# A change to a kernel

A Trainium2 kernel in raw Bass. Each change is traced through the code before it is run; then its result is given, and at the end why.

## The inputs

From the reference program:

~~~python
kernel_name = 'mk_perceiver_d2_seqx_r4_526a19'
~~~

The reference program's inputs, by name, type and shape:

~~~text
x: float32 [16, 64, 256]
ctx_1024: float32 [16, 256, 256]
fside_BxSxS2_0: float32 [16, 64, 256]
mask_BxSxS2_ik1: int32 [16, 64, 256]
L0_xattn_wq_k: float32 [256, 256]
L0_xattn_wq_b: float32 [256]
L0_xattn_wk_k: float32 [256, 256]
L0_xattn_wk_b: float32 [256]
L0_xattn_wv_k: float32 [256, 256]
L0_xattn_wv_b: float32 [256]
L0_xattn_wo_k: float32 [256, 256]
L0_xattn_wo_b: float32 [256]
L0_attn_Wq: float32 [256, 256]
L0_attn_bq: float32 [256]
L0_attn_Wk: float32 [256, 256]
L0_attn_bk: float32 [256]
L0_attn_Wv: float32 [256, 256]
L0_attn_bv: float32 [256]
L0_attn_Wr: float32 [256, 512]
L0_attn_br: float32 [512]
L0_attn_Wo: float32 [256, 256]
L0_attn_bo: float32 [256]
L0_ffn_gate_w: float32 [8, 256]
L0_ffn_gate_b: float32 [8]
L0_ffn_expert_w: float32 [8, 256, 256]
L0_ffn_expert_b: float32 [8, 256]
L1_xattn_W_q: float32 [256, 256]
L1_xattn_b_q: float32 [256]
L1_xattn_W_k: float32 [256, 256]
L1_xattn_b_k: float32 [256]
L1_xattn_W_v: float32 [256, 256]
L1_xattn_b_v: float32 [256]
L1_xattn_W_o: float32 [256, 256]
L1_xattn_b_o: float32 [256]
L1_attn_a_params: float32 [128]
L1_attn_B_w: float32 [256, 256]
L1_attn_C_w: float32 [256, 256]
L1_attn_D: float32 [256]
L1_ffn_norm1_w: float32 [256]
L1_ffn_Wq: float32 [256, 256]
L1_ffn_Wk: float32 [256, 64]
L1_ffn_Wv: float32 [256, 64]
L1_ffn_Wo: float32 [256, 256]
L1_ffn_norm2_w: float32 [256]
L1_ffn_router_w: float32 [256, 8]
L1_ffn_router_b: float32 [8]
L1_ffn_W1: float32 [8, 256, 1024]
L1_ffn_b1: float32 [8, 1024]
L1_ffn_W2: float32 [8, 256, 1024]
L1_ffn_b2: float32 [8, 1024]
L1_ffn_W3: float32 [8, 1024, 256]
L1_ffn_b3: float32 [8, 256]
~~~

## The kernel

This version passes the check below. Parts that the changes do not touch are left out, as marked.

~~~python
from contextlib import ExitStack
import numpy as np
import concourse.bass as bass
from concourse import mybir
F32 = mybir.dt.float32
F16 = mybir.dt.float16
I32 = mybir.dt.int32
U32 = mybir.dt.uint32
ALU = mybir.AluOpType
ACT = mybir.ActivationFunctionType
AX = mybir.AxisListType
P = 128
SEQS, SEQ, D = 16, 64, 256
KEYS = 256
TOKENS = SEQS * SEQ
TILES = TOKENS // P
DC = D // P
HEADS, DH = 16, 16
PAIRS = HEADS // 2
ROT = 32
EXPERTS = 8
FF = 1024
FT = FF // P
# ... lines 24 to 27 left out
BIG = 3.0e38
# ... lines 29 to 45 left out
        self.sem, self.base = sem, base
def hold(eng, signal, n):
    if isinstance(n, int) and n <= 0:
        return
    eng.wait_ge(signal.sem, n + (signal.base + CREDIT))
def at_most(n, top):
    return min(n, top) if isinstance(n, int) else n
def skewed(eng, n, lag, step, unroll=2):
    peeled = max(-(-lag // unroll), 1)
    for k in range(peeled * unroll):
        step(k, k % unroll, k // unroll)
    with eng.Fori(peeled, n // unroll) as h:
        for s in range(unroll):
            step(unroll * h + s, s, h)
    for k in range(n, n + lag):
        step(k, k % unroll, k // unroll)
def live(k, lag, n):
    return 0 <= k - lag < n if isinstance(k, int) else True
class Chain:
    def __init__(self, eng, sem):
        self.eng, self.sem, self.n = eng, sem, 0
    def link(self, ins):
        ins.then_inc(self.sem, 1)
        self.n += 1
        self.eng.wait_ge(self.sem, self.n)
    def mark(self, ins):
        ins.then_inc(self.sem, 1)
        self.n += 1
    def join(self):
        self.eng.wait_ge(self.sem, self.n)
    def restart(self):
        if self.n:
            self.join()
            self.eng.sem_clear(self.sem)
            self.n = 0
def build(nc, t, upto=9):
    ctx = ExitStack()
    with ctx:
        def sb(name, cols, dt=F32):
            return ctx.enter_context(nc.sbuf_tensor(name, [P, cols], dt))
        def sem(name):
            return ctx.enter_context(nc.semaphore(name))
        W = {}
        early = sb("early", sum(sum(PACKS[pack].values()) for pack in EARLY))
        taken = 0
        for pack, fields in PACKS.items():
# ... lines 92 to 97 left out
            W[pack] = {"whole": whole}
            at = 0
            for name, cols in fields.items():
                W[pack][name] = whole[:, at:at + cols]
                at += cols
        def kc(ap, n):
            return ap.rearrange("p (c n) -> p c n", n=n)
        ident = W["const"]["ident"]
        x = sb("x", TILES * D)
        xn_all = sb("xn_all", TILES * D)
        xt_all = sb("xt_all", DC * TOKENS)
        XT = xt_all[:, :].rearrange("p (c n) -> p c n", c=DC)
        xn = sb("xn", D)
        stat6 = sb("stat6", 6)
# ... lines 112 to 117 stand in the diff
        pt = sb("pt", 2 * PAIRS * 2 * P)
        ctx_t = sb("ctx_t", 2 * DC * KEYS)
        gp = sb("gp", 2 * KEYS)
        mask_i = sb("mask_i", 2 * KEYS, I32)
# ... lines 122 to 146 left out
        topi = sb("topi", TILES * 8, U32)
        topf = sb("topf", TILES * 8)
        hot = sb("hot", TILES * EXPERTS)
        hot2 = sb("hot2", TILES * EXPERTS)
# ... lines 151 to 159 stand in the diff
        rowR = sb("rowR", P)
        rowI = sb("rowI", P)
        rot = sb("rot", 2 * D)
        rot2 = sb("rot2", 2 * D)
# ... lines 164 to 171 left out
        def part_of(both, part):
            n = both.shape[1] // 2
            return both[:, part * n:(part + 1) * n]
        xt_split = xn_all[:, :].bitcast(F16)
# ... lines 176 to 178 left out
        ps = ctx.enter_context(nc.psum_tensor("ps", [P, 8 * 512], F32))
        S = ps[:, 0:2048]
        AB = ps[:, 2048:3072]
# ... lines 182 to 203 left out
        G = {
# ... lines 205 to 210 left out
            "ssm": signals(each(TILES, "x_copied v_projected rotated summed modulated projected biased resid stats "
                                       "rstd normed")),
            "rope": signals(each(TILES, "squared rstd roped turned xt")),
            "la": signals({**inner_counts, **each(TILES, "squared summed_up")}),
# ... lines 215 to 217 left out
        loads = {"first": ["x", "const"], "xa0": ["xa0"], "sa": ["sa"], "ffn": ["ffn"], "ssm": ["four", "ssm"],
                 "late": ["xa1", "la", "moe"]}
        load_sems = {name: sem(f"loaded_{name}") for name in loads}
        loaded = {a: (load_sems[name], 16 * len(of)) for name, of in loads.items() for a in of}
        ctx_loaded = [sem(f"ctx_loaded{s}") for s in range(2)]
        mask_loaded = [sem(f"mask_loaded{s}") for s in range(2)]
        def ctx_count(st, h):
            return 16 * (h + 1) + (16 * (SEQS // 2) if st == "xa1" else 0)
        w_loaded = [sem(f"w_loaded{s}") for s in range(2)]
        dve_chain, pool_chain = sem("dve_chain"), sem("pool_chain")
# ... lines 228 to 233 stand in the diff
        def tile(ap, h):
            return ap[:, bass.ts(h, D)]
        XA = ["xa0", "xa1"]
        PREV = {"xa0": "ln", "sa": "xa0", "ffn": "sa", "xa1": "ffn", "ssm": "xa1", "rope": "ssm", "la": "rope"}
        ORDER = ["ln", "xa0", "sa", "ffn", "xa1", "ssm", "rope", "la", "moe"]
        RUN = ORDER[:upto]
        @block.sync
        def _(sp):
            for counter, _ in shared.values():
                sp.sem_inc(counter, CREDIT)
            sp.dma_start(x[:, :], t["x"]).then_inc(loaded["x"][0], 16)
            for name in ("const", "xa0", "sa", "ffn", "four", "ssm"):
                sp.dma_start(W[name]["whole"], t[name]).then_inc(loaded[name][0], 16)
            def load_context(st, b, s):
                hold(sp, G[st]["v_projected"], b - 1)
                sp.sem_inc(sp_passed, 1)
# ... lines 250 to 252 left out
            def load_mask(b, s):
                hold(sp, G["xa0"]["weighted"], 4 * (b - 1))
                sp.sem_inc(sp_passed, 1)
                hold(sp, G["xa0"]["negated"], b - 1)
                sp.sem_inc(sp_passed, 1)
# ... lines 258 to 270 left out
            for name in ("xa1", "la", "moe"):
                sp.dma_start(W[name]["whole"], t[name]).then_inc(loaded[name][0], 16)
# ... lines 273 to 294 left out
        def _(pe):
            pe.wait_ge(*loaded["const"])
# ... lines 297 to 322 left out
            def cross(st):
# ... lines 324 to 326 left out
                pe.wait_ge(*loaded[st])
# ... lines 328 to 425 left out
            def inner(st, rows):
# ... lines 427 to 430 left out
                pe.wait_ge(*loaded[st])
# ... lines 432 to 495 left out
                skewed(pe, TILES, 4, step)
            def choose(w, base):
                for c in range(CHUNKS):
                    for k in range(DC):
                        last = pe.matmul(S[0:EXPERTS, c * 512:(c + 1) * 512], kc(w, 8)[:, k, :],
                                         XT[:, k, c * 512:(c + 1) * 512], start=k == 0, stop=k == DC - 1)
                last.then_inc(prep_mm, 1)
                pe.wait_ge(prep_dve, base)
                for i in range(TILES):
                    last = pe.transpose(S[:, 1024 + i * 8:1024 + (i + 1) * 8], gateT[0:8, i * P:(i + 1) * P],
                                        ident[0:8, 0:8])
                last.then_inc(prep_mm, 1)
            if "xa0" in RUN:
                cross("xa0")
            if "sa" in RUN:
                inner("sa", SA_ROWS)
            if "ffn" in RUN:
                g, w = G["ffn"], W["ffn"]
                pe.wait_ge(*loaded["ffn"])
# ... lines 515 to 521 stand in the diff
                        e, hh = n // 2, n % 2
                        hold(pe, g["relued"], 16 * i + n - 3)
                        o = (n % 4) * 512
                        for k in range(DC):
                            last = pe.matmul(S[:, o:o + P], we[:, k, e, hh * P:(hh + 1) * P],
# ... lines 527 to 536 left out
                pe.wait_ge(prep_dve, 3)
# ... lines 538 to 543 left out
                        hold(pe, g["xt"], k - 1)
                        turn_rows(g, k - 1)
                skewed(pe, TILES, 1, step)
            if "xa1" in RUN:
# ... lines 548 to 568 stand in the diff
                def project(i, s):
                    hold(pe, g["x_copied"], i + 1)
                    hold(pe, g["rotated"], i)
                    for k in range(DC):
                        last = pe.matmul(AB[:, 0:D], xs[:, s * D + k * P:s * D + (k + 1) * P], kc(wb[:, :], D)[:, k, :],
                                         start=k == 0, stop=k == DC - 1)
                    last.then_inc(g["v_projected"].sem, 1)
                def sum_over_time(i, s):
                    hold(pe, g["rotated"], i + 1)
                    hold(pe, g["modulated"], i)
                    for c in range(DC):
                        last = pe.matmul(S[:, c * P:(c + 1) * P], rot[:, s * D + c * P:s * D + (c + 1) * P],
                                         W["const"]["tri"], start=True, stop=True)
                    last.then_inc(g["summed"].sem, 1)
                def out(i, s):
                    hold(pe, g["modulated"], i + 1)
                    hold(pe, g["resid"], i)
                    for c in range(DC):
                        last = pe.matmul(M[:, 256:512], rot2[:, s * D + c * P:s * D + (c + 1) * P],
                                         kc(cg[:, :], D)[:, c, :], start=c == 0, stop=c == DC - 1)
# ... lines 589 to 608 left out
            if "moe" in RUN:
                g, w = G["moe"], W["moe"]
                pe.wait_ge(*loaded["moe"])
                hold(pe, G["la"]["xt"], TILES)
                choose(w["router_w"], 6)
                pe.wait_ge(prep_dve, 7)
                for i in range(TILES):
                    pe.transpose(S[0:8, i * P:(i + 1) * P], comb[:, i * 8:(i + 1) * 8], ident).then_inc(prep_mm, 1)
                pe.wait_ge(prep_dve, 8)
                for i in range(TILES):
                    if i >= 2:
                        pe.wait_ge(prep_dve, 9 + i - 2)
                    o = (i % 2) * 512
                    pe.matmul(AB[:, o:o + D], combT[0:8, i * P:(i + 1) * P], w["b3"][0:8, :],
                              start=True, stop=True).then_inc(prep_mm, 1)
                pe.wait_ge(prep_dve, 9 + TILES)
# ... lines 625 to 658 left out
        def _(act):
# ... lines 660 to 664 left out
            def copy_turned(g, h):
                hold(act, g["turned"], h + 1)
                act.activation(XT[:, :, bass.ts(h, P)], C[:, 0:256].rearrange("p (c n) -> p c n", c=DC), ACT.Copy)\
                   .then_inc(g["xt"].sem, 1)
            skewed(act, TILES, 0, lambda k, s, h: copy_turned(G["ln"], k))
            def cross(st):
                g, w = G[st], W[st]
                act.wait_ge(*loaded[st])
# ... lines 673 to 679 left out
                def copy_values(b, s):
                    hold(act, g["v_summed"], b + 1)
                    act.activation(v_part(0, s), vsum[:, :], ACT.Copy).then_inc(g["v_hi"].sem, 1)
                def copy_probs(b, s, chunks):
                    for c in chunks:
                        hold(act, g["p_turned"], 4 * b + c + 1)
                        act.activation(p_part(0, s)[:, c * 512:(c + 1) * 512],
                                       AB[:, (c % 2) * 512:(c % 2 + 1) * 512], ACT.Copy).then_inc(g["pt_hi"].sem, 1)
                def exps(b, s):
                    for n in range(PAIRS):
                        hold(act, g["masked"], 8 * b + n + 1)
                        p = probs[:, s * 2048 + n * KEYS:s * 2048 + (n + 1) * KEYS]
                        act.activation(p, p, ACT.Exp, bias=mx[:, s * HEADS + n:s * HEADS + n + 1], scale=-1.0,
                                       accum_out=ssum[:, s * HEADS + n:s * HEADS + n + 1])\
                           .then_inc(g["powered"].sem, 1)
                def plain_exps(b, s):
                    hold(act, g["maxima"], 2 * b + 2)
                    for n in range(PAIRS):
                        o = (n % 4) * 512 + (n // 4) * KEYS
                        last = act.activation(probs[:, s * 2048 + n * KEYS:s * 2048 + (n + 1) * KEYS], S[:, o:o + KEYS],
                                              ACT.Exp, bias=mx[:, s * HEADS + n:s * HEADS + n + 1],
                                              accum_out=ssum[:, s * HEADS + n:s * HEADS + n + 1])
# ... lines 702 to 717 left out
            def inner(st, width, scale):
                g = G[st]
                def exps(i, s):
                    hold(act, g["maxima"], i + 1)
                    for n in range(HEADS):
                        p = probs[:, s * 2048 + n * SEQ:s * 2048 + (n + 1) * SEQ]
                        last = act.activation(p, p if st == "la" else S[:, n * SEQ:(n + 1) * SEQ], ACT.Exp, scale=scale,
                                              bias=mx[:, s * HEADS + n:s * HEADS + n + 1],
                                              accum_out=ssum[:, s * HEADS + n:s * HEADS + n + 1])
                    last.then_inc(g["exped"].sem, 1)
                def step(k, s, h):
                    if live(k, 1, TILES):
                        hold(act, g["v_summed"], k)
                        act.activation(v_part(0, 1 - s)[:, 0:D], vsum[:, 0:D], ACT.Copy).then_inc(g["v_hi"].sem, 1)
# ... lines 732 to 735 left out
                    if live(k, 0, TILES):
                        hold(act, g["qk_summed"], k + 1)
                        act.activation(k_part(0, s)[0:width], scratch[0:width, :], ACT.Copy)\
                           .then_inc(g["qk_hi"].sem, 1)
                    if live(k, 3, TILES) and st == "la":
                        hold(act, g["resid"], k - 2)
                        hold(act, g["rstd"], k - 3)
                        act.activation(junk[:, :], tile(xn_all, k - 3), ACT.Square, scale=D ** -0.5,
                                       accum_out=mv[:, 0:1]).then_inc(g["squared"].sem, 1)
                    if live(k, 2, TILES):
                        hold(act, g["p_turned"], k - 1)
                        act.activation(p_part(0, s)[:, 0:1024], AB[:, :], ACT.Copy).then_inc(g["pt_hi"].sem, 1)
                    if live(k, 1, TILES):
                        exps(k - 1, 1 - s)
                skewed(act, TILES, 4, step)
            if "xa0" in RUN:
                cross("xa0")
            if "sa" in RUN:
# ... lines 754 to 759 stand in the diff
                        hold(act, g["expert"], 16 * i + n + 1)
                        if n < 2:
                            out = acc[:, s * D + n * P:s * D + (n + 1) * P]
                        else:
                            hold(act, g["added"], 14 * i + max(n - 5, 0))
                            out = relu[:, (n % 4) * P:(n % 4 + 1) * P]
                        act.activation(out, S[:, (n % 4) * 512:(n % 4) * 512 + P], ACT.Relu, bias=bec[:, n:n + 1],
                                       scale=counts[:, n // 2:n // 2 + 1]).then_inc(g["relued"].sem, 1)
                def step(k, s, h):
                    if live(k, 0, TILES):
                        relus(k, s)
                    if live(k, 1, TILES):
                        copy_turned(g, k - 1)
                skewed(act, TILES, 1, step)
            if "xa1" in RUN:
                cross("xa1")
# ... lines 776 to 789 stand in the diff
                g, w = G["moe"], W["moe"]
                act.wait_ge(prep_dve, 6)
                act.wait_ge(made, 5)
                act.activation(wgt[:, 8:16], wgt[:, 0:8], ACT.Exp).then_inc(prep_act, 1)
                hold(act, G["la"]["summed_up"], TILES)
                act.activation(part_of(xt_split, 0), xt_all[:, :], ACT.Copy).then_inc(prep_act, 1)
                def step(k, u, h):
# ... lines 797 to 803 left out
                    for f in range(FT):
                        if split:
                            r = slice(f * 512, (f + 1) * 512)
                            act.activation(part_of(w12[s], 0)[:, r], w12_in[:, r], ACT.Copy).then_inc(g["w12_hi"].sem, 1)
                        if gates:
                            hold(act, g["hidden"], 8 * m + f + 1)
                            hold(act, g["gated"], 8 * m + f - 1)
                            act.sem_inc(act_passed, 1)
                            act.activation(gated[:, (f % 2) * CHUNK:(f % 2 + 1) * CHUNK],
                                           S[:, (f % 2) * 1024:(f % 2) * 1024 + 512], ACT.Silu,
                                           bias=w["b1"][:, bass.ds(e * FT + f, 1)]).then_inc(g["silued"].sem, 1)
                skewed(act, CHUNKS * EXPERTS, 1, step, unroll=4)
        @block.gpsimd
        def _(pool):
            chain = Chain(pool, pool_chain)
            for i, value in enumerate((-0.5, LN_EPS, RMS_EPS)):
# ... lines 820 to 829 stand in the diff
                inverse_root(g, h, 1, mv[:, 1:2], "stats", "rstd")
            def add_bias(g, h, bias, ready):
                hold(pool, ready, h + 1)
                pool.tensor_tensor(tile(x, h), tile(x, h), bias, ALU.add).then_inc(g["biased"].sem, 1)
            def ln_step(k, s, h):
                root_of_variance(G["ln"], k)
                chain.restart()
            skewed(pool, TILES, 0, ln_step)
            def split_values(g, i, s, cols):
                hold(pool, g["v_hi"], i + 1)
                pool.tensor_tensor(v_part(1, s)[:, 0:cols], vsum[:, 0:cols], v_part(0, s)[:, 0:cols], ALU.subtract)\
                    .then_inc(g["v_lo"].sem, 1)
            def cross(st):
                g, w, prev = G[st], W[st], G[PREV[st]]
                pool.wait_ge(*loaded[st])
                def negate_mask(b, s, h):
                    pool.wait_ge(mask_loaded[s], 64 * (h + 1))
                    hold(pool, g["masked"], 8 * (b - 1))
                    settle()
                    pool.tensor_scalar(neg[:, s * KEYS:(s + 1) * KEYS], mask_i[:, s * KEYS:(s + 1) * KEYS],
                                       1.0e9, -1.0e9, ALU.mult, ALU.add).then_inc(G["xa0"]["negated"].sem, 1)
                def weigh(b, s):
                    for c in range(4):
# ... lines 853 to 855 left out
                        pool.tensor_tensor(p, p, gw, ALU.mult).then_inc(g["weighted"].sem, 1)
                def step(k, s, h):
# ... lines 858 to 868 left out
                    if st == "xa1" and live(k, 3, SEQS) and s == 0:
                        hold(pool, g["normed"], h - 1)
                        settle()
                        pool.tensor_copy(tile(xn_all, h - 2), xn[:, :]).then_inc(g["kept"].sem, 1)
# ... lines 873 to 880 left out
            def inner(st):
                g, w, prev = G[st], W[st], G[PREV[st]]
                pool.wait_ge(*loaded[st])
                def step(k, s, h):
                    if live(k, 0, TILES):
                        copy_tile(g, prev["xt"], k, s, "v_projected")
                        if st == "sa":
                            hold(pool, prev["normed"], k + 1)
# ... lines 889 to 891 left out
                    if live(k, 3, TILES):
                        if st == "sa":
                            root_of_variance(g, k - 3)
                        else:
                            inverse_root(g, k - 3, 2, mv[:, 0:1], "squared", "rstd")
                            pool.tensor_tensor(tile(x, k - 3), tile(x, k - 3), tile(xn_all, k - 3), ALU.add)\
                                .then_inc(g["summed_up"].sem, 1)
                    chain.restart()
                skewed(pool, TILES, 4, step)
            if "xa0" in RUN:
                cross("xa0")
# ... lines 903 to 908 stand in the diff
                    chain.restart()
                skewed(pool, TILES, 1, ffn_step)
            if "xa1" in RUN:
                cross("xa1")
            if "ssm" in RUN:
                g, w = G["ssm"], W["ssm"]
                pool.wait_ge(*loaded["ssm"])
                def ssm_step(k, s, h):
                    if live(k, 0, TILES):
# ... lines 918 to 920 left out
                        chain.link(pool.tensor_tensor(junk[:, :], tile(xn_all, k), w["d"], ALU.mult))
                        pool.tensor_tensor(tile(x, k), tile(x, k), junk[:, :], ALU.add).then_inc(g["biased"].sem, 1)
                    if live(k, 2, TILES):
                        root_of_variance(g, k - 2)
                    chain.restart()
# ... lines 926 to 932 stand in the diff
                inner("la")
            if "moe" in RUN:
                g = G["moe"]
                def split_weights(e, s, h):
# ... lines 937 to 939 left out
                    for f in range(FT):
                        r = slice(f * 256, (f + 1) * 256)
                        settle()
                        pool.tensor_copy(part_of(w3[s], 0)[:, r], w3_in[:, r]).then_inc(g["w3_hi"].sem, 1)
                        hold(pool, g["w3_hi"], 8 * e + f + 1)
                        pool.tensor_tensor(part_of(w3[s], 1)[:, r], w3_in[:, r], part_of(w3[s], 0)[:, r], ALU.subtract)
                        r = slice(f * 512, (f + 1) * 512)
                        hold(pool, g["w12_hi"], 8 * e + f + 1)
                        last = pool.tensor_tensor(part_of(w12[s], 1)[:, r], w12_in[:, r], part_of(w12[s], 0)[:, r],
                                                  ALU.subtract)
# ... lines 950 to 953 left out
        def _(dve):
            chain = Chain(dve, dve_chain)
            dve.wait_ge(*loaded["x"])
            dve.wait_ge(*loaded["const"])
            K = W["const"]
            def settle():
                dve.sem_inc(dve_passed, 1)
            def tile_stats(g, h):
                chain.link(dve.bn_stats(stat6[:, :], tile(x, h)))
                dve.bn_aggr(mv[:, :], stat6[:, :]).then_inc(g["stats"].sem, 1)
            def normalise(g, h, out):
                hold(dve, g["rstd"], h + 1)
                dve.tensor_scalar(out, tile(x, h), mv[:, 0:1], rstd[:, :], ALU.subtract, ALU.mult)\
                   .then_inc(g["normed"].sem, 1)
            def add_output(g, h, src):
# ... lines 969 to 971 left out
                dve.tensor_tensor(tile(x, h), src, tile(x, h), ALU.add).then_inc(g["resid"].sem, 1)
# ... lines 973 to 980 left out
            def cross(st):
                g, w = G[st], W[st]
                dve.wait_ge(*loaded[st])
# ... lines 984 to 1023 left out
                def split_probs(b, s):
                    for c in range(4):
                        hold(dve, g["pt_hi"], 4 * b + c + 1)
                        r = slice(c * 512, (c + 1) * 512)
                        dve.tensor_tensor(p_part(1, s)[:, r], AB[:, (c % 2) * 512:(c % 2 + 1) * 512],
                                          p_part(0, s)[:, r], ALU.subtract).then_inc(g["pt_lo"].sem, 1)
                def mask_scores(b, s):
# ... lines 1031 to 1033 left out
                    for n in range(PAIRS):
                        o = (n % 4) * 512 + (n // 4) * KEYS
                        dve.tensor_tensor_reduce(out=probs[:, s * 2048 + n * KEYS:s * 2048 + (n + 1) * KEYS],
                                                 in0=S[:, o:o + KEYS], in1=neg[:, s * KEYS:(s + 1) * KEYS],
                                                 scale=-1.0, scalar=BIG, op0=ALU.add, op1=ALU.min,
                                                 accum_out=mx[:, s * HEADS + n:s * HEADS + n + 1])\
# ... lines 1040 to 1083 left out
            def inner(st, rows, scale):
                g, w = G[st], W[st]
                dve.wait_ge(*loaded[st])
# ... lines 1087 to 1120 left out
                def split_probs(i, s):
                    hold(dve, g["pt_hi"], i + 1)
                    dve.tensor_tensor(p_part(1, s)[:, 0:1024], AB[:, :], p_part(0, s)[:, 0:1024], ALU.subtract)\
                       .then_inc(g["pt_lo"].sem, 1)
                def row_maxima(i, s):
# ... lines 1126 to 1134 left out
                    dve.tensor_scalar(m, m, scale, None, ALU.mult).then_inc(g["maxima"].sem, 1)
# ... lines 1136 to 1151 left out
                def step(k, s, h):
# ... lines 1153 to 1171 left out
                    if live(k, 3, TILES):
                        if st == "sa":
                            normalise(g, k - 3, xn[:, :])
                        else:
                            hold(dve, g["rstd"], k - 2)
                            dve.scalar_tensor_tensor(out=xn[:, :], in0=tile(xn_all, k - 3), scalar=rstd[:, :],
                                                     in1=w["norm2"], op0=ALU.mult, op1=ALU.mult)\
                               .then_inc(g["normed"].sem, 1)
                    chain.restart()
                skewed(dve, TILES, 4, step)
            def choose(bias, mm):
                dve.wait_ge(prep_mm, mm)
                dve.tensor_scalar(gateT[0:8, :], S[0:8, 0:TOKENS], bias[0:8, :], None, ALU.add).then_inc(prep_dve, 1)
                dve.wait_ge(prep_mm, mm + 1)
# ... lines 1186 to 1190 left out
                for i in range(TILES):
                    r = slice(i * 8, (i + 1) * 8)
                    chain.mark(dve.max_index(topi[:, r], top[:, r], logit[:, r]))
                chain.join()
                chain.link(dve.tensor_copy(topf[:, :], topi[:, :]))
                for i in range(TILES):
                    for rank, dst in ((0, hot), (1, hot2)):
                        chain.mark(dve.tensor_scalar(dst[:, i * 8:(i + 1) * 8], K["iota"],
                                                     topf[:, i * 8 + rank:i * 8 + rank + 1], None, ALU.is_equal))
                chain.join()
            if "xa0" in RUN:
                cross("xa0")
            if "sa" in RUN:
                inner("sa", SA_ROWS, SA_SCALE)
            if "ffn" in RUN:
                g, w = G["ffn"], W["ffn"]
                dve.wait_ge(*loaded["ffn"])
                choose(w["gate_b"], 1)
                chain.link(dve.tensor_tensor(hot[:, :], hot[:, :], hot2[:, :], ALU.add))
                dve.tensor_reduce(hot2[:, 0:8], hot[:, :].rearrange("p (t e) -> p e t", e=8), AX.X, ALU.add)\
                   .then_inc(prep_dve, 1)
                dve.wait_ge(prep_mm, 3)
# ... lines 1213 to 1218 stand in the diff
                        hold(dve, g["relued"], 16 * i + n + 1)
                        if n >= 4:
                            hold(dve, g["added"], 14 * i + n - 3)
                        a = acc[:, s * D + (n % 2) * P:s * D + (n % 2 + 1) * P]
                        dve.tensor_tensor(a, a, relu[:, (n % 4) * P:(n % 4 + 1) * P], ALU.add).then_inc(g["added"].sem, 1)
                def step(k, s, h):
# ... lines 1225 to 1230 left out
                        normalise(g, k - 1, xn[:, :])
                    chain.restart()
                skewed(dve, TILES, 1, step)
            if "xa1" in RUN:
# ... lines 1235 to 1272 stand in the diff
                chain.restart()
                def turn_phase(src, real, imag, forward, out, s):
                    a = acc[:, 0:D].rearrange("p (c n) -> p c n", c=DC)
                    v = src.rearrange("p (c n) -> p c n", c=DC)
                    chain.mark(dve.tensor_tensor(a, v, real.unsqueeze(1).broadcast_to([P, DC, P]), ALU.mult))
                    b = acc[:, D:2 * D]
                    chain.mark(dve.tensor_tensor(b[:, 0:P], src[:, P:2 * P], imag, ALU.mult))
                    chain.link(dve.tensor_tensor(b[:, P:2 * P], src[:, 0:P], imag, ALU.mult))
                    chain.mark(dve.tensor_tensor(out[:, s * D:s * D + P], acc[:, 0:P], b[:, 0:P],
                                                 ALU.subtract if forward else ALU.add))
                    return dve.tensor_tensor(out[:, s * D + P:(s + 1) * D], acc[:, P:2 * P], b[:, P:2 * P],
                                             ALU.add if forward else ALU.subtract)
                def step(k, s, h):
# ... lines 1286 to 1288 left out
                    if live(k, 0, TILES):
                        hold(dve, g["v_projected"], k + 1)
                        turn_phase(AB[:, 0:D], rowR[:, :], rowI[:, :], False, rot, s).then_inc(g["rotated"].sem, 1)
                        hold(dve, g["rotated"], k + 1)
                    if live(k, 1, TILES):
                        hold(dve, g["summed"], k)
                        turn_phase(S[:, 0:D], tabR[:, :], tabI[:, :], True, rot2, 1 - s).then_inc(g["modulated"].sem, 1)
                        hold(dve, g["modulated"], k)
                    if live(k, 2, TILES):
                        normalise(g, k - 2, tile(xn_all, k - 2))
                    chain.restart()
                skewed(dve, TILES, 2, step)
            if "rope" in RUN:
                g = G["rope"]
                dve.wait_ge(*loaded["la"])
                def step(k, s, h):
# ... lines 1305 to 1311 stand in the diff
                        chain.mark(dve.tensor_tensor(acc[:, j * P:(j + 1) * P], v, K[tab], ALU.mult))
                    chain.join()
                    hold(dve, g["turned"], k)
                    dve.tensor_tensor(rot[:, 0:P], acc[:, 0:P], acc[:, P:2 * P], ALU.subtract)
                    dve.tensor_tensor(rot[:, P:2 * P], acc[:, 2 * P:3 * P], acc[:, 3 * P:4 * P], ALU.add)\
                       .then_inc(g["roped"].sem, 1)
                    chain.restart()
                skewed(dve, TILES, 0, step)
            if "la" in RUN:
                inner("la", LA_ROWS, LA_SCALE)
            if "moe" in RUN:
                g, w = G["moe"], W["moe"]
                dve.wait_ge(*loaded["moe"])
# ... lines 1325 to 1331 stand in the diff
                for dst, wi in ((hot, 24), (hot2, 16)):
                    v = dst[:, :].rearrange("p (t e) -> p t e", e=8)
                    chain.mark(dve.tensor_tensor(v, v, wgt[:, wi:wi + 8].unsqueeze(2).broadcast_to([P, 8, 8]), ALU.mult))
                chain.join()
                dve.tensor_tensor(comb[:, :], hot[:, :], hot2[:, :], ALU.add).then_inc(prep_dve, 1)
                dve.wait_ge(prep_mm, 15)
                dve.tensor_copy(combT[0:8, :], S[0:8, 0:TOKENS]).then_inc(prep_dve, 1)
                hold(dve, G["la"]["summed_up"], TILES)
                for i in range(TILES):
# ... lines 1341 to 1347 stand in the diff
                chain.restart()
                def gate(m, u, h):
                    c = u % 2
                    e = 2 * h + u // 2
                    hi, lo = (part_of(hid[c], part).rearrange("p (f n) -> p f n", f=FT) for part in range(2))
                    if not isinstance(m, int) or m >= 2:
                        hold(dve, g["chunk_out"], 4 * (m - 1))
                    for f in range(FT):
                        hold(dve, g["silued"], 8 * m + f + 1)
                        hold(dve, g["gated_lo"], 8 * m + f)
                        dve.scalar_tensor_tensor(out=product, in0=S[:, (f % 2) * 1024 + 512:(f % 2 + 1) * 1024],
                                                 scalar=w["b2"][:, bass.ds(e * FT + f, 1)],
                                                 in1=gated[:, (f % 2) * CHUNK:(f % 2 + 1) * CHUNK],
                                                 op0=ALU.add, op1=ALU.mult).then_inc(g["gated"].sem, 1)
                        hold(dve, g["gated"], 8 * m + f + 1)
                        dve.tensor_copy(hi[:, f, :], product).then_inc(g["gated_hi"].sem, 1)
                        hold(dve, g["gated_hi"], 8 * m + f + 1)
                        dve.tensor_tensor(lo[:, f, :], product, hi[:, f, :], ALU.subtract).then_inc(g["gated_lo"].sem, 1)
                def combine(m, u, e):
                    c = u % 2
                    for i in range(4):
# ... lines 1369 to 1372 left out
                        dve.scalar_tensor_tensor(out=xt, in0=sums[i],
                                                 scalar=comb[:, bass.ds(e + tok * 8, 1)], in1=xt,
                                                 op0=ALU.mult, op1=ALU.add).then_inc(g["out"].sem, 1)
# ... lines 1376 to 1393 left out
def constants():
# ... lines 1395 to 1404 left out
    half = D // 2
# ... lines 1406 to 1409 left out
def fourier():
# ... lines 1411 to 1413 left out
    fwd = np.concatenate([np.cos(ang), -np.sin(ang)], axis=1)
    fwd[:, P] = alternate
    inv = np.concatenate([np.cos(ang), -np.sin(ang)], axis=1) * 2.0 / D
# ... lines 1417 to 1420 left out
    sines = -2.0 * np.sin(2 * np.pi * turns / D)
# ... lines 1422 to 1466 left out
    both = np.concatenate([f["W1"], f["W2"]], axis=2)
# ... lines 1468 to 1485 left out
~~~

## The check

Each version is built for the chip and then run in the instruction-level simulator with its race detector on. The run must end, and the outputs must be finite and agree with the reference within bounds. A version can fail by a data race, a semaphore race, a deadlock, NaN or inf, wrong values, a read of memory that it has not written, or a refusal by the build. The simulator fills memory that was never written with NaN and refuses most reads of bytes that still belong to an earlier tile.

## Change 1, to the kernel above

~~~diff
--- before.py
+++ after.py
@@ -112,6 +112,7 @@
         mv = sb("mv", 2)
         var = sb("var", 1)
         rstd = sb("rstd", 1)
+        rstd2 = sb("rstd2", 2)
         half = sb("half", 3)
         junk = sb("junk", D)
         probs = sb("probs", 2 * PAIRS * KEYS)
@@ -151,9 +152,11 @@
         logit = sb("logit", TILES * EXPERTS)
         gateT = sb("gateT", TOKENS)
         ones = sb("ones", P)
+        two = sb("two", 1)
         wb = sb("wb", DC * D)
         cg = sb("cg", DC * D)
         lam = sb("lam", 8)
+        omega, sq, den, lr, li, sq2, lr2, li2 = (lam[:, i:i + 1] for i in range(8))
         tabR = sb("tabR", 2 * SEQ)
         tabI = sb("tabI", 2 * SEQ)
         tabt = sb("tabt", SEQ)
@@ -228,6 +231,7 @@
         dve_passed, pool_passed, act_passed, sp_passed = (sem(e + "_passed") for e in ("dve", "pool", "act", "sp"))
         made = sem("made")
         prep_mm, prep_dve, prep_act = sem("prep_mm"), sem("prep_dve"), sem("prep_act")
+        tables = sem("tables")
         final_ready = G["moe"]["out"]
         stored = sem("stored")
         block = ctx.enter_context(nc.Block())
@@ -515,7 +519,20 @@
                 hold(pe, G["sa"]["xt"], TILES)
                 choose(w["gate_w"], 1)
                 pe.wait_ge(prep_dve, 2)
-                pe.matmul(S[:, 1280:1288], ones[:, :], hot2[:, 0:8], start=True, stop=True).then_inc(prep_mm, 1)
+                pe.matmul(S[:, 1280:1288], ones[:, :], hot2[:, 0:8], start=True, stop=True)
+                pe.wait_ge(*loaded["ssm"])
+                pe.wait_ge(*loaded["four"])
+                pe.matmul(S[:, 1288:1289], W["four"]["sines"], W["ssm"]["a"], start=True, stop=True)\
+                    .then_inc(prep_mm, 1)
+                bw, ct = kc(W["ssm"]["bw"], D), kc(W["ssm"]["ct"], D)
+                fwd, inv = kc(W["four"]["fwd"], D), kc(W["four"]["inv"], D)
+                hold(pe, G["sa"]["pt_lo"], TILES)
+                for at, a, b in ((0, bw, fwd), (512, inv, ct)):
+                    for m in range(DC):
+                        for k in range(DC):
+                            last = pe.matmul(AB[:, at + m * D:at + (m + 1) * D], a[:, k, m * P:(m + 1) * P], b[:, k, :],
+                                             start=k == 0, stop=k == DC - 1)
+                last.then_inc(prep_mm, 1)
                 we = w["we"].rearrange("p (c e h) -> p c e h", c=DC, e=EXPERTS)
                 def experts(i, s):
                     for n in range(2 * EXPERTS):
@@ -548,21 +565,8 @@
                 cross("xa1")
             if "ssm" in RUN:
                 g, w = G["ssm"], W["ssm"]
-                pe.wait_ge(*loaded["ssm"])
-                pe.wait_ge(*loaded["four"])
-                bw, ct = kc(w["bw"], D), kc(w["ct"], D)
-                fwd, inv = kc(W["four"]["fwd"], D), kc(W["four"]["inv"], D)
+                pe.wait_ge(tables, 1)
                 hold(pe, G["xa1"]["weighted"], 4 * SEQS)
-                for m in range(DC):
-                    for k in range(DC):
-                        pe.matmul(S[:, m * D:(m + 1) * D], bw[:, k, m * P:(m + 1) * P], fwd[:, k, :],
-                                  start=k == 0, stop=k == DC - 1)
-                for m in range(DC):
-                    for k in range(DC):
-                        pe.matmul(S[:, 512 + m * D:512 + (m + 1) * D], inv[:, k, m * P:(m + 1) * P], ct[:, k, :],
-                                  start=k == 0, stop=k == DC - 1)
-                pe.matmul(S[:, 1024:1025], W["four"]["sines"], w["a"], start=True, stop=True).then_inc(prep_mm, 1)
-                pe.wait_ge(prep_dve, 4)
                 pe.transpose(S[:, 1024:1024 + P], tabR[:, :], ident)
                 pe.transpose(S[:, 1024 + P:1024 + 2 * P], tabI[:, :], ident).then_inc(prep_mm, 1)
                 pe.wait_ge(prep_dve, 5)
@@ -754,6 +758,9 @@
                 inner("sa", P, SA_SCALE)
             if "ffn" in RUN:
                 g = G["ffn"]
+                act.wait_ge(prep_mm, 4)
+                act.activation(wb[:, :], AB[:, 0:512], ACT.Copy)
+                act.activation(cg[:, :], AB[:, 512:1024], ACT.Copy).then_inc(prep_act, 1)
                 act.wait_ge(prep_dve, 3)
                 def relus(i, s):
                     for n in range(2 * EXPERTS):
@@ -776,14 +783,14 @@
             if "rope" in RUN:
                 g = G["rope"]
                 def step(k, s, h):
-                    hold(act, G["ssm"]["normed"], k + 1)
-                    hold(act, g["rstd"], k)
-                    act.activation(junk[:, :], tile(xn_all, k), ACT.Square, scale=D ** -0.5,
-                                           accum_out=mv[:, 0:1])\
-                       .then_inc(g["squared"].sem, 1)
-                    copy_turned(g, k)
+                    if live(k, 0, TILES):
+                        hold(act, g["rstd"], k)
+                        act.activation(junk[:, :], tile(xn_all, k), ACT.Square, scale=D ** -0.5,
+                                       accum_out=mv[:, 0:1]).then_inc(g["squared"].sem, 1)
+                    if live(k, 1, TILES):
+                        copy_turned(g, k - 1)
                 hold(act, G["ssm"]["normed"], TILES)
-                skewed(act, TILES, 0, step)
+                skewed(act, TILES, 1, step)
             if "la" in RUN:
                 inner("la", 4 * DH, LA_SCALE)
             if "moe" in RUN:
@@ -820,10 +827,10 @@
                 pool.memset(half[:, i:i + 1], value).then_inc(made, 1)
             pool.memset(ones[:, :], 1.0).then_inc(made, 1)
             pool.wait_ge(made, 4)
-            def inverse_root(g, h, eps, source, waited, signal):
+            def inverse_root(g, h, eps, source, waited, signal, out=rstd[:, :]):
                 hold(pool, g[waited], h + 1)
                 chain.link(pool.tensor_tensor(var[:, :], source, half[:, eps:eps + 1], ALU.add))
-                pool.tensor_tensor(rstd[:, :], var[:, :], half[:, 0:1], ALU.pow).then_inc(g[signal].sem, 1)
+                pool.tensor_tensor(out, var[:, :], half[:, 0:1], ALU.pow).then_inc(g[signal].sem, 1)
             def settle():
                 pool.sem_inc(pool_passed, 1)
             def root_of_variance(g, h):
@@ -903,6 +910,36 @@
             if "sa" in RUN:
                 inner("sa")
             if "ffn" in RUN:
+                def times(out, a, b):
+                    return pool.tensor_tensor(out, a, b.broadcast_to([P, a.shape[1]]), ALU.mult)
+                pool.wait_ge(prep_dve, 4)
+                chain.mark(pool.memset(two[:, :], 2.0))
+                chain.mark(pool.memset(tabR[:, 0:1], 1.0))
+                chain.link(pool.memset(tabI[:, 0:1], 0.0))
+                m, a, b = 1, (lr, li), (lr2, li2)
+                while m < SEQ:
+                    lo, hi = slice(0, m), slice(m, 2 * m)
+                    (ar, ai), (br, bi) = a, b
+                    chain.mark(times(tabR[:, hi], tabR[:, lo], ar))
+                    chain.link(times(tabt[:, lo], tabI[:, lo], ai))
+                    chain.link(pool.tensor_tensor(tabR[:, hi], tabR[:, hi], tabt[:, lo], ALU.subtract))
+                    chain.mark(times(tabI[:, hi], tabI[:, lo], ar))
+                    chain.link(times(tabt[:, lo], tabR[:, lo], ai))
+                    chain.link(pool.tensor_tensor(tabI[:, hi], tabI[:, hi], tabt[:, lo], ALU.add))
+                    chain.mark(times(sq, ai, ai))
+                    chain.mark(times(sq2, ar, ar))
+                    chain.link(times(bi, ar, ai))
+                    chain.mark(pool.tensor_tensor(br, sq2, sq, ALU.subtract))
+                    chain.link(times(bi, bi, two[:, :]))
+                    a, b = b, a
+                    m *= 2
+                settle()
+                pool.tensor_copy(tabR[:, SEQ:], tabR[:, 0:SEQ]).then_inc(pool_chain, 1)
+                pool.tensor_copy(tabI[:, SEQ:], tabI[:, 0:SEQ]).then_inc(pool_chain, 1)
+                chain.n += 2
+                chain.join()
+                pool.sem_inc(tables, 1)
+                chain.restart()
                 def ffn_step(k, s, h):
                     if live(k, 1, TILES):
                         root_of_variance(G["ffn"], k - 1)
@@ -926,7 +963,8 @@
                 skewed(pool, TILES, 2, ssm_step)
             if "rope" in RUN:
                 def rope_step(k, s, h):
-                    inverse_root(G["rope"], k, 2, mv[:, 0:1], "squared", "rstd")
+                    hold(pool, G["rope"]["roped"], k - 1)
+                    inverse_root(G["rope"], k, 2, mv[:, 0:1], "squared", "rstd", rstd2[:, s:s + 1])
                     chain.restart()
                 skewed(pool, TILES, 0, rope_step)
             if "la" in RUN:
@@ -1213,6 +1251,14 @@
                 chain.link(dve.tensor_scalar(counts[:, :], S[:, 1280:1288], 1.0 / (2 * TOKENS), None, ALU.mult))
                 dve.tensor_tensor(bec[:, :].rearrange("p (e f) -> p e f", e=8), w["be"].rearrange("p (e f) -> p e f", e=8),
                                   counts[:, :].unsqueeze(2).broadcast_to([P, 8, 2]), ALU.mult).then_inc(prep_dve, 1)
+                chain.link(dve.tensor_copy(omega, S[:, 1288:1289]))
+                chain.link(dve.tensor_tensor(sq, omega, omega, ALU.mult))
+                chain.link(dve.tensor_scalar(den, sq, 1.0, None, ALU.add))
+                chain.link(dve.reciprocal(sq2, den))
+                chain.link(dve.tensor_scalar(sq, sq, -1.0, 1.0, ALU.mult, ALU.add))
+                chain.link(dve.tensor_tensor(lr, sq, sq2, ALU.mult))
+                dve.tensor_scalar(li, omega, sq2, -2.0, ALU.mult, ALU.mult).then_inc(prep_dve, 1)
+                dve.wait_ge(prep_dve, 4)
                 chain.restart()
                 def add_experts(i, s):
                     for n in range(2, 2 * EXPERTS):
@@ -1235,38 +1281,8 @@
                 cross("xa1")
             if "ssm" in RUN:
                 g = G["ssm"]
-                dve.wait_ge(prep_mm, 4)
-                chain.mark(dve.tensor_copy(wb[:, :], S[:, 0:512]))
-                chain.mark(dve.tensor_copy(cg[:, :], S[:, 512:1024]))
-                col = [lam[:, i:i + 1] for i in range(8)]
-                omega, sq, den, lr, li, sq2, lr2, li2 = col
-                chain.link(dve.tensor_copy(omega, S[:, 1024:1025]))
-                chain.link(dve.tensor_tensor(sq, omega, omega, ALU.mult))
-                chain.link(dve.tensor_scalar(den, sq, 1.0, None, ALU.add))
-                chain.link(dve.reciprocal(sq2, den))
-                chain.link(dve.tensor_scalar(sq, sq, -1.0, 1.0, ALU.mult, ALU.add))
-                chain.mark(dve.tensor_tensor(lr, sq, sq2, ALU.mult))
-                chain.link(dve.tensor_scalar(li, omega, sq2, -2.0, ALU.mult, ALU.mult))
-                chain.mark(dve.memset(tabR[:, 0:1], 1.0))
-                chain.link(dve.memset(tabI[:, 0:1], 0.0))
-                m = 1
-                while m < SEQ:
-                    chain.link(dve.tensor_scalar(tabt[:, 0:m], tabI[:, 0:m], li, None, ALU.mult))
-                    chain.link(dve.scalar_tensor_tensor(out=tabR[:, m:2 * m], in0=tabR[:, 0:m], scalar=lr,
-                                                        in1=tabt[:, 0:m], op0=ALU.mult, op1=ALU.subtract))
-                    chain.link(dve.tensor_scalar(tabt[:, 0:m], tabR[:, 0:m], li, None, ALU.mult))
-                    chain.link(dve.scalar_tensor_tensor(out=tabI[:, m:2 * m], in0=tabI[:, 0:m], scalar=lr,
-                                                        in1=tabt[:, 0:m], op0=ALU.mult, op1=ALU.add))
-                    chain.mark(dve.tensor_tensor(sq, li, li, ALU.mult))
-                    chain.link(dve.tensor_tensor(sq2, lr, lr, ALU.mult))
-                    chain.mark(dve.tensor_tensor(lr2, sq2, sq, ALU.subtract))
-                    chain.link(dve.tensor_scalar(li2, lr, li, 2.0, ALU.mult, ALU.mult))
-                    lr, lr2, li, li2 = lr2, lr, li2, li
-                    m *= 2
-                dve.tensor_copy(tabR[:, SEQ:], tabR[:, 0:SEQ])
-                dve.tensor_copy(tabI[:, SEQ:], tabI[:, 0:SEQ]).then_inc(prep_dve, 1)
-                dve.wait_ge(prep_dve, 4)
                 dve.wait_ge(prep_mm, 5)
+                dve.wait_ge(tables, 1)
                 dve.tensor_copy(rowR[:, :], S[:, 1024:1024 + P])
                 dve.tensor_copy(rowI[:, :], S[:, 1024 + P:1024 + 2 * P]).then_inc(prep_dve, 1)
                 dve.wait_ge(prep_dve, 5)
@@ -1305,7 +1321,7 @@
                     hold(dve, g["rstd"], k + 1)
                     hold(dve, g["roped"], k)
                     xr = rot2[:, 0:D]
-                    chain.link(dve.scalar_tensor_tensor(out=xr, in0=tile(xn_all, k), scalar=rstd[:, :],
+                    chain.link(dve.scalar_tensor_tensor(out=xr, in0=tile(xn_all, k), scalar=rstd2[:, s:s + 1],
                                                         in1=W["la"]["norm1"], op0=ALU.mult, op1=ALU.mult))
                     xe, xo = (xr.rearrange("p (n a) -> p n a", a=2)[:, :, a] for a in range(2))
                     for j, (v, tab) in enumerate(((xe, "cos"), (xo, "sin"), (xe, "sin"), (xo, "cos"))):
@@ -1325,7 +1341,7 @@
                 choose(w["router_b"], 6)
                 tops = top[:, :].rearrange("p (t r) -> p t r", r=8)
                 dve.tensor_tensor(wgt[:, 0:8], tops[:, :, 1], tops[:, :, 0], ALU.subtract).then_inc(made, 1)
-                dve.wait_ge(prep_act, 1)
+                dve.wait_ge(prep_act, 2)
                 chain.link(dve.tensor_scalar(wgt[:, 16:24], wgt[:, 8:16], 1.0, None, ALU.add))
                 chain.link(dve.reciprocal(wgt[:, 24:32], wgt[:, 16:24]))
                 chain.link(dve.tensor_tensor(wgt[:, 16:24], wgt[:, 8:16], wgt[:, 24:32], ALU.mult))
@@ -1341,7 +1357,7 @@
                     dve.wait_ge(prep_mm, 16 + i)
                     o = (i % 2) * 512
                     dve.tensor_tensor(tile(x, i), AB[:, o:o + D], tile(x, i), ALU.add).then_inc(prep_dve, 1)
-                dve.wait_ge(prep_act, 2)
+                dve.wait_ge(prep_act, 3)
                 dve.tensor_tensor(part_of(xt_split, 1), xt_all[:, :], part_of(xt_split, 0), ALU.subtract)\
                    .then_inc(prep_dve, 1)
                 dve.wait_ge(prep_dve, 9 + TILES)
~~~

### Trace

1. Hunks in order.
- Buffers `rstd2` (2 columns) and `two` (1 column) are new, and the eight `lam` columns get names.
- Semaphore `tables` is new.
- PE ffn: the sines matmul goes to S column 1288, and eight matmuls go to AB (banks 4 and 5).
- PE ssm: the same matmuls leave, and `tables` replaces prep_dve 4.
- ACT ffn: AB is copied to `wb` and `cg`, with prep_act +1.
- ACT rope: the turned copy lags by one tile.
- Pool: `inverse_root` takes an `out`, ffn builds the power tables, and rope writes `rstd2`.
- DVE ffn: omega through li are computed, with prep_dve +1. The ssm table code is removed. Rope reads `rstd2`. The prep_act waits become 2 and 3.

2. Counts.
- prep_mm: ffn `choose` gives 1 and 2, sines gives 3, the AB group 4, the ssm transposes 5, the moe `choose` 6 and 7. DVE waits 3, 5 and `choose(..., 6)`; ACT waits 4. These agree.
- prep_dve: gateT 1, hot2 2, bec 3, li 4, rowI 5, moe gateT 6. PE's `choose(w["router_w"], 6)` agrees.
- prep_act: cg 1, Exp 2, the xt_split part 3. The printed waits are 2 and 3.

3. Is AB free for the new matmuls? PE holds `G["sa"]["xt"]` at 8 and `G["sa"]["pt_lo"]` at 8. `pt_lo` comes from the DVE subtract, which itself waits on ACT's `pt_hi`, so both readers of AB are done. PE next uses AB in xa1, after expert matmuls that hold on `relued`. ACT raises that count after its two AB copies in its FIFO. The same increment covers PE's later reads of wb and cg.

4. Are the moved operands loaded? PE waits on `loaded["ssm"]` and `loaded["four"]` before sines, bw, fwd, inv and ct are read. Both packs come from SP's opening loop, so no load waits on ffn.

5. Pool table arithmetic. At m=1, a=(lam3, lam4) and b=(lam6, lam7).
- tabR[1] = 1·lr − 0·li and tabI[1] = 0·lr + 1·li.
- The overwrite of tabt comes after the linked subtract that reads it.
- sq and sq2 are columns 1 and 5. br = sq2 − sq follows a link that waits for all three products, and bi = ar·ai·2 follows too.
- The final link of the trip covers the marked br. At m=8 the slices are 0:8 and 8:16; at m=32 they are 0:32 and 32:64, which ends the loop.
- `two`, tabR[0] and tabI[0] are set before the link. The tail copies add 2 to the chain and to `chain.n`; `join` precedes `sem_inc(tables, 1)`.
Every Pool read of a Pool result has a semaphore wait between. Operands are SBUF fp32, and the `[P,1]` broadcasts are step-0 reads.

6. Handover of lam: DVE's lr is linked, and li increments prep_dve to 4. Pool waits for 4 before it touches sq or sq2. DVE itself waits for 4 before `chain.restart()`. PE and DVE wait `tables` before they read tabR and tabI.

7. Removed ssm wait: PE transposes into S 1024:1280 now follow `weighted` at 64 and `tables`, without a DVE wait from the ssm stage. The earlier matmuls wrote banks 0, 1 and 2 behind that same `weighted` hold, the sines result included in bank 2. The xa1 order between `weighted` and the S readers rests partly on omitted lines; no new bank is involved.

8. Rope, k=0: ACT squares, Pool writes rstd2[0], DVE reads slot 0. At k=2 Pool holds `roped` at 1, so tile 0's reader of slot 0 is done. At k=7 it holds 6, so tile 5, the last user of slot 1, is done. ACT's mv write holds `rstd` at k, after Pool read the previous value. ACT k=8 only copies tile 7. xt k−1 is reached after squared k, which needs only rstd k−1 to be finished, so there is no cycle.

9. PSUM bank 2 in ffn. S columns 1024 to 1535 are one bank. DVE's order is counts (reads 1280:1288), bec `.then_inc(prep_dve, 1)` giving 3, and only then `chain.link(dve.tensor_copy(omega, S[:, 1288:1289]))`. What keeps PE away from bank 2 until that copy is done?
- PE's wait ahead of its expert loop is still `pe.wait_ge(prep_dve, 3)`.
- Expert n=0 writes column 0 onward, n=1 writes 512 onward, and n=2 has o=1024, writing 1024:1152 in bank 2.
- Its hold is `relued` at 16·0+2−3 = −1, which `hold` skips.
- Prep_dve 4 is awaited by Pool and DVE, by no printed PE line. Lines 527 to 536 are left out.

10. Does the bank matter when bytes differ? In the earlier code DVE was done with logits and transposes by prep_dve 2, which PE awaits anyway. The only S read still open then was counts at 1280:1288, which shares no byte with experts but shares bank 2. The wait for 3 covers exactly that read. The Trainium skill's PSUM page says a TensorE write and a VectorE read on one bank and quadrant collide even at disjoint columns, and that guarding must be by bank. The omega read falls outside that guard.

11. Could timing hide it? After signalling prep_mm 3, PE runs eight 256-column fp32 matmuls, then n=0 and n=1, before n=2. DVE needs two short operations and then the copy. Actual overlap is unlikely, so a detector that looks only at simultaneous access would stay silent; one that asks for an ordering edge finds none.

12. Weighing. Counts, tables, lam handover and the rope double buffer hold on the printed lines. The one open place is DVE's read of S column 1288 against PE's expert n=2 write in bank 2. No byte is overwritten, so values should be right; the likely failure is a reported PSUM bank race. Doubt remains over whether the detector demands ordering for disjoint bytes in a bank.

Verdict before the run: it fails with a data race (chance of passing: 40 in 100).

### Result

The version failed with a data race.

~~~text
PsumBankConflict: PSUM bank conflict (core 0): PE WRITE(ps) and the earlier DVE READ(ps) both use PSUM bank 2, partitions 0-31, and nothing orders them: the earlier instruction is DVE instruction #744 and engine PE is only synchronized with DVE instructions through #743.
Prior Instruction I-9877 : DVE TensorCopy out=[dt.float32@lam_set:[[8, 128], [1, 1]]] in=[dt.float32@ps_set+1288:[[4096, 128], [1, 1]]]  update:S[dve_chain]++1
Current Instruction I-2072 :  PE Matmult out=[dt.float32@ps_set+1024:[[4096, 128], [1, 128]]] in=[dt.float32@xt_all_set:[[2048, 128], [1, 128]], dt.float32@early_set+6429:[[10285, 128], [1, 128]]] start_tensor_calc=True stop_tensor_calc=False tile_size=(128, 128) tile_position=(0, 0) 
~~~

## Trying a fix

Step 9 found it: DVE #744 is the omega copy from S column 1288, and #743 is the bec multiply that raises prep_dve to 3, where PE's ordering stops. The copy must precede that increment, so the existing wait for 3 covers it.

~~~diff
--- before.py
+++ after.py
@@ -1250,7 +1250,7 @@
                 dve.wait_ge(prep_mm, 3)
                 chain.link(dve.tensor_scalar(counts[:, :], S[:, 1280:1288], 1.0 / (2 * TOKENS), None, ALU.mult))
+                chain.link(dve.tensor_copy(omega, S[:, 1288:1289]))
                 dve.tensor_tensor(bec[:, :].rearrange("p (e f) -> p e f", e=8), w["be"].rearrange("p (e f) -> p e f", e=8),
                                   counts[:, :].unsqueeze(2).broadcast_to([P, 8, 2]), ALU.mult).then_inc(prep_dve, 1)
-                chain.link(dve.tensor_copy(omega, S[:, 1288:1289]))
                 chain.link(dve.tensor_tensor(sq, omega, omega, ALU.mult))
                 chain.link(dve.tensor_scalar(den, sq, 1.0, None, ALU.add))
~~~

Both bank 2 reads now complete, each by its own chain link, before bec raises prep_dve to 3, and PE's expert writes follow that count. The sines matmul already precedes prep_mm 3, so omega is ready. No count or buffer changes. What remains is a fault hidden behind this one, most likely in bank order at the start of the ssm stage, where the lines before the transposes are partly left out. Chance of passing: 85 in 100.

The patched version passed the check.

The run confirms that completing the omega copy before `bec` raises `prep_dve` to 3 closes the bank 2 conflict, and that no second fault was hidden; the patched version was not run on a chip. The patch cures the fault. It gives up only that `bec`, and with it count 3, now waits for one more copy. PE's `pe.wait_ge(prep_dve, 3)` raised to 4 is another place to mend. No hunk was tested alone.

## Why change 1 failed

The deciding rule is to guard by bank and not by address; it comes from the message and from the Trainium skill's PSUM page. Before the change, count 3 covered DVE's last bank 2 read in the ffn stage, `counts`, and omega was read in the ssm stage, where PE waited for `prep_dve` 4 before its transposes into that bank. By that page a chip would be harmed if the two accesses overlapped in time: `PSUM_COLLISION`, and possibly wrong data in the colliding read, which here would reach omega and every table built on it. Whether they overlap is not run.

The trace in hindsight. The forecast was right. Step 9 decided it, with bank 2, o=1024 and the skipped hold of −1; step 10 supplied the bank rule. Step 11 is incomplete: it counts the eight AB matmuls as delay, but PE also waits for `prep_dve` 3, so only the four matmuls of n=0 and n=1 surely lie between the `bec` signal and n=2. Its claim about likely overlap is a guess. Step 9 left open the omitted lines after the experts' matmuls, and step 12 left open whether the checker wants an ordering for disjoint bytes; the message settles both. Step 7 rested partly on omitted xa1 lines; the patched version passes with that hunk unchanged. The trace named no second fault, and the run showed none.

To carry over. When a change adds or moves a PSUM access, check that a semaphore wait orders it against every access of another engine to the same bank and quadrant, even at disjoint columns. An existing wait covers a new read only if the read completes before the increment that the wait counts.
